# A change to a kernel

A Trainium2 kernel in raw Bass. Each change is traced through the code before it is run; then its result is given, and at the end why.

## The inputs

From the reference program:

~~~python
kernel_name = 'mk_perceiver_d1_seqx_r4_7f30c4'
~~~

The reference program's inputs, by name, type and shape:

~~~text
x: float32 [16, 64, 256]
ctx_1024: float32 [16, 1024, 256]
L0_xattn_cos: float32 [1024, 32]
L0_xattn_sin: float32 [1024, 32]
L0_xattn_ln_lat_g: float32 [256]
L0_xattn_ln_lat_b: float32 [256]
L0_xattn_ln_ctx_g: float32 [256]
L0_xattn_ln_ctx_b: float32 [256]
L0_xattn_Wq: float32 [256, 1024]
L0_xattn_Wkv: float32 [256, 2048]
L0_xattn_Wo: float32 [1024, 256]
L0_xattn_bo: float32 [256]
L0_attn_Wqkv: float32 [768, 256]
L0_attn_bqkv: float32 [768]
L0_attn_Wout: float32 [256, 256]
L0_attn_bout: float32 [256]
L0_attn_proj: float32 [16, 16, 64]
L0_ffn_Wg: float32 [256, 8]
L0_ffn_W1: float32 [8, 256, 1024]
L0_ffn_b1: float32 [8, 1024]
L0_ffn_W2: float32 [8, 1024, 256]
L0_ffn_b2: float32 [8, 256]
~~~

## The kernel

This version passes the check below. Parts that the changes do not touch are left out, as marked.

~~~python
from contextlib import ExitStack
import numpy as np
import concourse.bass as bass
from concourse import mybir
F32 = mybir.dt.float32
F32R = mybir.dt.float32r
U32 = mybir.dt.uint32
I32 = mybir.dt.int32
ALU = mybir.AluOpType
ACT = mybir.ActivationFunctionType
P = 128
B, N, D = 16, 64, 256
S = 1024
H, DH = 16, 64
HALF = DH // 2
INNER = H * DH
KC = D // P
PAIRS = H // 2
ST = S // P
TOK = B * N
TT = TOK // P
STEPS = B * PAIRS
QUADS = STEPS // 4
HT = ST // 2
HALF_S = S // 2
TILES = B * ST
# ... lines 27 to 31 left out
FT = F // P
E = 8
TOPK = 2
ROWS = P
# ... lines 36 to 40 left out
AH, AD, AM = 16, 16, 64
# ... lines 42 to 44 left out
def build(nc, x, ctx_1024, cos, sin, lat_g, lat_b, ctx_g, ctx_b, Wq, Wkv, Wo, bo, Wqkv, bqkv, Wout, bout, proj,
          Wg, W1, b1, W2, b2, out):
    with ExitStack() as ctx:
        def sem(name):
            return ctx.enter_context(nc.semaphore(name))
        def sb(name, shape, dt=F32, scope=ctx):
            return scope.enter_context(nc.sbuf_tensor(name, shape, dt))
        ident = sb("ident", [P, P])
# ... lines 53 to 68 stand in the diff
        feat_w = sb("feat_w", [P, 2, P])
        with ExitStack() as middle:
            vbd = sb("vbd", [P, 2, AH, 2 * (AD + 1)], F32, middle)
        h_lo_0 = sb("h_lo_0", [P, 2 * AH * 2 * (AD + 1)], F32R)
# ... lines 73 to 75 left out
        before = sb("before", [P, TT + 1, E])
# ... lines 77 to 79 left out
        xattn = ctx.enter_context(ExitStack())
        wk_hi = sb("wk_hi", [P, KC, INNER], F32R, xattn)
        wk_lo = sb("wk_lo", [P, KC, INNER], F32R, xattn)
        wv = sb("wv", [P, KC, INNER], F32, xattn)
        ctab = sb("ctab", [P, S], F32, xattn)
        stab = sb("stab", [P, S], F32, xattn)
        ct = sb("ct", [P, 3, 2, KC, HALF_S], F32R, xattn)
# ... lines 87 to 93 stand in the diff
            vec_rows = sb("vec_rows", [4 * KC, P], F32, first)
            xl_st6 = sb("xl_st6", [P, TT, 6], F32, first)
            xl_mom = sb("xl_mom", [P, TT, 2], F32, first)
            xl_vpe = sb("xl_vpe", [P, TT], F32, first)
            xl_sum = sb("xl_sum", [P, TT], F32, first)
            xl_rsd = sb("xl_rsd", [P, TT], F32, first)
            xl_nmr = sb("xl_nmr", [P, TT], F32, first)
            sb("between", [P, 1312 + S], F32, first)
            wq_raw = sb("wq_raw", [P, KC, INNER], F32, first)
            sb("between_2", [P, KC, INNER], F32, first)
            latT = sb("latT", [P, KC, TOK], F32, first)
        zt = sb("zt", [P, KC, 512], F32, xattn)
        lsum = sb("lsum", [P, 4 * N], F32, xattn)
        o_part = sb("o_part", [P, 4 * N], F32, xattn)
        kw = sb("kw", [P, 2, S], F32, xattn)
# ... lines 109 to 116 stand in the diff
        wqkv_raw = raw[:, 1, 0:6]
        lin = ctx.enter_context(ExitStack())
        with ExitStack() as middle:
# ... lines 120 to 182 left out
        w2_hi, w2_lo, h_lo = (w2_hi_0, w2_hi_1), (w2_lo_0, w2_lo_1), (h_lo_0, h_lo_1)
        xs = sb("xs", [P, XB, D + 2], F32, lin)
# ... lines 185 to 190 stand in the diff
        psK, psS = flat[:, 0:1024], flat[:, 1024:2048]
# ... lines 192 to 198 stand in the diff
        bias_ld, lsum_ld = sem("bias_ld"), sem("lsum_ld")
        bias_ps, bias_done, wv_done = sem("bias_ps"), sem("bias_done"), sem("wv_done")
        vec2_ld, wout_ld, misc_ld, b2_ld, proj_ld = (sem(n) for n in ("vec2_ld", "wout_ld", "misc_ld", "b2_ld", "proj_ld"))
# ... lines 202 to 205 left out
        fill_done, fill_st, scattered, prefix_done, rank_ps, count_done, slot_done, group_done, chosen = (
            sem(n) for n in ("fill_done", "fill_st", "scattered", "prefix_done", "rank_ps", "count_done", "slot_done", "group_done", "chosen"))
# ... lines 208 to 214 stand in the diff
        f_ps, f_done, am_ps, am_done, c_ps, rec_done, att_done = (sem(n) for n in ("f_ps", "f_done", "am_ps", "am_done", "c_ps", "rec_done", "att_done"))
        b1_done = sem("b1_done")
        den_done, attT_ps, attT_done, w_ps, x1b_done, x2_done = (sem(n) for n in ("den_done", "attT_ps", "attT_done", "w_ps", "x1b_done", "x2_done"))
        xfT_ps, xfT_done, logit_ps, logit_done = (sem(n) for n in ("xfT_ps", "xfT_done", "logit_ps", "logit_done"))
        top_done, gap_done, gap_exp, gate_done = (sem(n) for n in ("top_done", "gap_done", "gap_exp", "gate_done"))
        second_done = sem("second_done")
# ... lines 221 to 227 stand in the diff
        latT_ps, latT_done, latT_dve = sem("latT_ps"), sem("latT_done"), sem("latT_dve")
# ... lines 229 to 236 stand in the diff
        z_ps, zt_done, o_ps, o_half, o_sum, o_done = (
            sem(n) for n in ("z_ps", "zt_done", "o_ps", "o_half", "o_sum", "o_done"))
        part_hi_done, part_lo_done, h_split = sem("part_hi_done"), sem("part_lo_done"), sem("h_split")
        y_ps, y_done, bo_ld, x2_ld, xbo_done = (sem(n) for n in ("y_ps", "y_done", "bo_ld", "x2_ld", "xbo_done"))
        def wait(eng, s, count):
            if count > 0:
                eng.wait_ge(s, count)
        def there(j):
            return 0 <= j < STEPS
        def due(j, first):
            return j >= first and (j - first) % 4 == 0 and (j - first) // 4 < QUADS
        def expert_of(eng, g):
            return eng.value_load(group_expert[0:1, g:g + 1], min_val=0, max_val=E - 1)
        def tile_at(n):
            return n // HT % 3, n % HT
        def half_of(j):
            return 2 * (j // PAIRS) + j % 4 // 2
        def pairs_of(j):
            return [j % PAIRS // 4 * 4 + j % 2 * 2 + a for a in range(2)]
# ... lines 256 to 262 stand in the diff
            return raw[:, 1, g % 2 * 4 + f // 2, f % 2 * ROWS:(f % 2 + 1) * ROWS]
        def h_bank(g, f):
            return bank[:, (0, 1, 3)[(g * FT // 2 + f // 2) % 3], f % 2 * ROWS:(f % 2 + 1) * ROWS]
        def xs_bank(g):
            return bank[:, 2 if g else 4]
# ... lines 268 to 274 stand in the diff
            return wq_part(p_lo, n)
        def lat_parts(part):
            return xc[:, 2, part].rearrange("p t d -> p (t d)").rearrange("p (k n) -> p k n", k=KC)
# ... lines 278 to 285 left out
        def _(sp):
# ... lines 287 to 302 left out
            sp.dma_start(wk_raw[:], kv[:, :, 0:INNER]).then_inc(wk_ld, 16)
            sp.dma_start(wv[:], kv[:, :, INNER:2 * INNER]).then_inc(wv_ld, 16)
            sp.dma_start(w_last[:], Wkv[D - 1, INNER:2 * INNER].partition_broadcast(P)).then_inc(w_last_ld, 16)
            sp.dma_start(g_last[:], ctx_g[D - 1:D].partition_broadcast(P)).then_inc(w_last_ld, 16)
# ... lines 307 to 318 stand in the diff
                for h in range(2):
                    sp.dma_start(wout_raw[:, r, h * P:(h + 1) * P].rearrange("p (g d) -> p g d", d=AD),
                                 Wout[r * P:(r + 1) * P, :].rearrange("p (g h d) -> p h g d", h=2, d=AD)[:, h]).then_inc(wout_ld, 16)
# ... lines 322 to 345 stand in the diff
                if j >= 0 and j % 4 == 0 and j // PAIRS + 2 < B:
                    n, f = j // PAIRS, j % PAIRS // 4
                    done = n * ST + (f + 1) * HT
                    sp.wait_ge(xT_ps, done)
                    sp.wait_ge(x_lo_done, done)
# ... lines 351 to 358 stand in the diff
                    sp.wait_ge(x_lo_done, TILES - 2 * ST + (i + 1) * HT)
                    sp.wait_ge(xT_ps, TILES - 2 * ST + (i + 1) * HT)
# ... lines 361 to 372 stand in the diff
                    sp.dma_start(wo[:, half], Wo.rearrange("(g p) n -> p g n", p=P)[:, half]).then_inc(wo_ld, 16)
            sp.wait_ge(ku_done, 2 * STEPS)
            sp.dma_start(v_bias[:], bqkv[2 * D:3 * D].partition_broadcast(P)).then_inc(misc_ld, 16)
# ... lines 376 to 394 left out
            def rows_in(g):
                at = sp.value_load(group_at[0:1, g:g + 1], min_val=0, max_val=E * TOK)
# ... lines 397 to 428 left out
        def _(pool):
            pool.memset(ident[:], 1.0).then_inc(ident_done, 1)
            pool.wait_ge(ident_done, 1)
            pool.affine_select(out=ident[:], in_=ident[:], compare_op=ALU.is_equal, fill=0.0, base=0,
# ... lines 433 to 436 left out
            pool.wait_ge(consts_done, 1)
# ... lines 438 to 449 stand in the diff
                pool.wait_ge(xl_stats, (c + 1) * TT // 2)
                pool.tensor_tensor(xl_vpe[:, t], xl_mom[:, t, 1], eps, ALU.add).then_inc(xl_var, 1)
                pool.wait_ge(xl_var, 3 * c + 1)
                pool.tensor_tensor(xl_sum[:, t], xl_vpe[:, t], eps, ALU.mult).then_inc(xl_var, 1)
                pool.wait_ge(xl_var, 3 * c + 2)
                pool.tensor_tensor(xl_vpe[:, t], xl_sum[:, t], xl_mom[:, t, 1], ALU.add).then_inc(xl_var, 1)
# ... lines 456 to 545 left out
        def _(act):
# ... lines 547 to 553 stand in the diff
                for k in range(1 if t < TT // 2 else KC):
                    last = act.activation(latT[:, k, t * P:(t + 1) * P], lat_bank(t, k), ACT.Identity,
                                          bias=vecs[:, 1, k:k + 1], scale=vecs[:, 0, k:k + 1])
# ... lines 557 to 571 stand in the diff
                        act.wait_ge(z_ps, 4 * n + 3 + c)
                        wait(act, o_ps, n)
# ... lines 574 to 585 stand in the diff
                    if t == 0 and j + 5 >= 3 * HT:
                        h = (j + 5) // HT - 3
                        act.wait_ge(z_ps, h // 2 * PAIRS + h % 2 * 2 + 6)
                    act.copy(xc[:, n, 0, t, 0:D - 1], raw[:, (j + 5) // ST % 2, (j + 5) % ST, 0:D - 1]).then_inc(x_hi_done, 1)
                if due(j, 7):
                    n = (j - 7) // 4
                    act.wait_ge(o_ps, n + 1)
                    wait(act, o_done, n)
                    act.copy(o_part[:], psO[1]).then_inc(o_half, 1)
# ... lines 595 to 603 stand in the diff
                act.wait_ge(q_ps, PAIRS * c + g + 1)
                act.copy(qo[:, g, c * 512:(c + 1) * 512], q_bank(g, c)).then_inc(q_act, 1)
            def latents_high(u):
                act.wait_ge(latT_done, TT // 2 + u + 1)
                act.copy(lat_part(0, u), latT[:, :, (TT // 2 + u) * P:(TT // 2 + u + 1) * P]).then_inc(part_hi_done, 1)
# ... lines 609 to 649 left out
            def weights_turned(n):
                act.wait_ge(lw_ps, n + 1)
                w, c = (woutT, n) if n < 2 else (wqkvT, n - 2)
# ... lines 653 to 659 stand in the diff
                if STEPS - 5 <= j <= STEPS:
                    weights_turned(j - STEPS + 7)
            def turned(t):
                act.wait_ge(xnT_ps, t + 1)
                act.copy(xnT[:, t % 2].rearrange("p k c -> p (k c)"), bank[:, 5, 0:D]).then_inc(xnT_done, 1)
# ... lines 665 to 751 left out
        def _(dve):
# ... lines 753 to 770 left out
            for t in range(2):
                dve.tensor_scalar(xl[:, t], xl[:, t], xl_mom[:, t, 0:1], xl_rsd[:, t:t + 1], ALU.subtract, ALU.mult).then_inc(xl_norm, 1)
            dve.wait_ge(vec_done, 1)
            for u in range(TT // 2):
                dve.wait_ge(latT_ps, u + 1)
                dve.tensor_scalar(latT[:, 1, u * P:(u + 1) * P], lat_bank(u, 1), vecs[:, 0, 1:2], vecs[:, 1, 1:2], ALU.mult, ALU.add).then_inc(latT_dve, 1)
# ... lines 777 to 795 stand in the diff
                    b, t = n // ST, n % ST
                    if t % HT == 0:
                        dve.wait_ge(ctx_ld[b % 2 * 2 + t // HT], 16 * (b // 2 + 1))
                    dve.bn_stats(bst[:, n % 2], raw[:, b % 2, t]).then_inc(bn_done, 1)
            def moments_taken(j):
                if ST <= j + 10 and there(j + 10):
                    i = j % 2
                    dve.wait_ge(bn_done, j + 11)
                    dve.bn_aggr(mv[:, i], bst[:, i]).then_inc(stats_done, 1)
            def clamped(j):
                if there(j):
                    dve.wait_ge(exp_done, j + 1)
                    dve.tensor_scalar(pr[:], pr[:], LOW, HIGH, ALU.max, ALU.min).then_inc(clamp_done, 1)
# ... lines 809 to 847 stand in the diff
                keys_turned(j, 0)
# ... lines 849 to 854 stand in the diff
                    dve.wait_ge(ctx_ld[t // HT], 16)
                    dve.wait_ge(xl_nmr_done, 2 * (t // HT) + 2)
                dve.bn_stats(xl_st6[:, t], raw[:, 0, t]).then_inc(bn_done, 1)
                dve.wait_ge(bn_done, t + 1)
                dve.bn_aggr(xl_mom[:, t], xl_st6[:, t]).then_inc(stats_done, 1)
# ... lines 860 to 862 left out
            def latents_low(u):
                dve.wait_ge(part_hi_done, PAIRS // 2 + u + 1)
                dve.tensor_tensor(lat_part(1, u), latT[:, :, (TT // 2 + u) * P:(TT // 2 + u + 1) * P], lat_part(0, u).bitcast(F32),
                                  ALU.subtract).then_inc(part_lo_done, 1)
# ... lines 867 to 869 left out
            for j in range(-8, -2):
                step(j)
                if j >= -6:
# ... lines 873 to 879 stand in the diff
            query_weights_low(2)
            query_weights_low(3)
            def moments(c, t):
                dve.bn_stats(st6[:, c, t], raw[:, 0, t]).then_inc(l_bn[c], 1)
                dve.wait_ge(l_bn[c], t + 1)
                dve.bn_aggr(mom[:, c, t], st6[:, c, t]).then_inc(l_stats[c], 1)
            def normalise(c, t):
# ... lines 887 to 891 left out
                dve.tensor_scalar(to, raw[:, 0, t], mom[:, c, t, 0:1], rsd[:, c, t:t + 1], ALU.subtract, ALU.mult).then_inc(xn_done[c], 1)
            def projected(t):
                dve.wait_ge(y_ps, t + 1)
                dve.tensor_tensor(raw[:, 0, t], y_bank(t), raw[:, 0, t], ALU.add).then_inc(y_done, 1)
                dve.wait_ge(y_done, t + 1)
                moments(0, t)
# ... lines 898 to 904 stand in the diff
                    last = dve.tensor_tensor(vbd[rows, t % 2, :, at:at + AD], bank[rows, 6, 0:D].rearrange("p (h d) -> p h d", h=AH),
                                             v_bias[rows, :].rearrange("p (h d) -> p h d", h=AH), ALU.add)
# ... lines 907 to 981 left out
            for j in range(STEPS):
# ... lines 983 to 988 left out
                if j == 3:
                    dve.wait_ge(bias_ps, 1)
                    dve.wait_ge(bias_done, 2)
                    value_weights(0)
                    value_weights(1)
# ... lines 994 to 1007 stand in the diff
                ranks = iota[:, 0:n].unsqueeze(2).to_broadcast([P, n, E])
                dve.tensor_tensor(n_over[:], rows_of.unsqueeze(2).to_broadcast([P, E, k]), thresholds[:].unsqueeze(1).to_broadcast([P, E, k]),
                                  op).then_inc(count_done, 1)
                dve.wait_ge(count_done, done + 1)
                dve.tensor_reduce(n_exp[:, 0], n_over[:], mybir.AxisListType.X, ALU.add).then_inc(count_done, 1)
# ... lines 1013 to 1169 left out
        def _(pe):
            pe.wait_ge(ident_done, 2)
            pe.wait_ge(crep_done, 1)
            for f in range(2):
                for t in range(ST):
# ... lines 1175 to 1181 stand in the diff
                else:
                    pe.wait_ge(xl_norm_act, t - 1)
                if t == 0:
                    pe.wait_ge(tab_done, 2)
                    pe.wait_ge(vec_done, 1)
# ... lines 1187 to 1191 left out
            def scores(j):
                if there(j):
                    pe.wait_ge(kr_done, j + 1)
                    wait(pe, exp_done, j)
                    at = j // PAIRS * N
                    for t in range(HT):
                        for a, g in enumerate(pairs_of(j)):
                            for c in range(2):
                                cols = slice(a * 512 + t * P + c * N, a * 512 + t * P + (c + 1) * N)
                                for h in range(2):
                                    rows = slice(h * DH, (h + 1) * DH)
# ... lines 1203 to 1205 left out
            def keys(j):
                if there(j):
                    h = half_of(j)
                    for a, g in enumerate(pairs_of(j)):
                        w = slice(g * P, (g + 1) * P)
                        wait(pe, ku_done, 2 * (j - 1) + a + 1)
                        if a == 0:
                            pe.wait_ge(ct_lo_done, HT * (h + 1))
                        parts = [(l, r, k) for k in range(KC) for l, r in ((wk_hi, 0), (wk_hi, 1), (wk_lo, 0))]
                        for m, (l, r, k) in enumerate(parts):
                            last = pe.matmul(psK[:, a * 512:(a + 1) * 512], l[:, k, w], ct[:, h % 3, r, k], start=(m == 0), stop=(m == len(parts) - 1))
                        last.then_inc(k_ps, 1)
# ... lines 1218 to 1224 stand in the diff
                        last = pe.transpose(psT[:, k * P:(k + 1) * P], raw[:, j // ST % 2, j % ST, k * P:(k + 1) * P], ident[:])
                    last.then_inc(xT_ps, 1)
            def sums(j):
                if there(j):
                    h, c = j // 2, j % 2
                    n, f, i = h // 2, h % 2, h % 2
                    slot_ = (h // 4 * 2 + f) % 3
                    cols = slice(c * P, (c + 1) * P)
                    pe.wait_ge(p_lo_done, 2 * h + 2)
                    pe.wait_ge(x_lo_done, HT * (h // 4 * 2 + f + 1))
                    if f == 0:
                        wait(pe, zt_done, 2 * (n - 1) + c + 1)
                    if j == 0:
                        pe.wait_ge(consts_done, 1)
                        pe.wait_ge(q_act, 2 * PAIRS - 1)
                    if slot_ == 2:
# ... lines 1241 to 1247 stand in the diff
                if due(j, 7):
                    n = (j - 7) // 4
# ... lines 1250 to 1263 stand in the diff
                        for k in range(KC):
                            for r in range(2):
# ... lines 1266 to 1272 stand in the diff
                keys(j + 2)
                outputs(j)
                sums(j - 2)
                if j in (STEPS - 2, STEPS - 1):
                    project_heads(j - STEPS + 2, 0, PAIRS)
# ... lines 1278 to 1280 left out
            def queries(g, c):
# ... lines 1282 to 1294 left out
                else:
                    pe.wait_ge(part_lo_done, g // 2 + 5)
                    w = slice(g % 2 * P, (g % 2 + 1) * P)
                    parts = [(l, r, k) for k in range(KC) for l, r in ((wq_high(g // 2), 0), (wq_high(g // 2), 1), (wq_low(g // 2), 0))]
                    for m, (l, r, k) in enumerate(parts):
# ... lines 1300 to 1313 stand in the diff
            for g in range(7):
# ... lines 1315 to 1338 left out
            def weights_turned(n):
# ... lines 1340 to 1346 left out
                for k in range(KC):
                    w, c = (wout_raw, n) if n < 2 else (wqkv_raw, n - 2)
                    last = pe.transpose(psT[:, k * P:(k + 1) * P], w[:, c, k * P:(k + 1) * P], ident[:])
                last.then_inc(lw_ps, 1)
            def late_turns(j):
# ... lines 1352 to 1358 stand in the diff
                    if due(j, 7):
                        pe.wait_ge(o_sum, (j - 7) // 4 * 2 + 1)
                    weights_turned(j - STEPS + 7)
            def project_heads(t, first, end):
                if first == 0 and t == 0:
                    pe.wait_ge(ku_done, 2 * STEPS)
# ... lines 1365 to 1408 left out
            def features(t):
# ... lines 1410 to 1417 left out
                for x_ in range(4):
                    for r in range(4):
                        rows = slice(r * HALF, (r + 1) * HALF)
                        last = pe.matmul(bank[:, r, x_ * P:(x_ + 1) * P], feat_w[rows, x_ % 2], qkT[rows, t % 2, x_], start=True, stop=True)
                last.then_inc(f_ps, 1)
            def products(t):
                pe.wait_ge(f_done, 2 * (t + 1))
                for g in range(APAIRS):
                    for b in range(2):
                        for h in range(2):
                            rows, cols = slice(h * AM, (h + 1) * AM), slice(b * N, (b + 1) * N)
# ... lines 1429 to 1568 left out
            def rows_out_parts(g, first, end):
# ... lines 1570 to 1573 left out
                for f in range(first, end):
                    if f == FT // 2:
                        pe.wait_ge(h_split, 4 * (g - EARLY + 1))
                    rows = slice(f * ROWS, (f + 1) * ROWS)
# ... lines 1578 to 1616 left out
~~~

## The check

Each version is built for the chip and then run in the instruction-level simulator with its race detector on. The run must end, and the outputs must be finite and agree with the reference within bounds. A version can fail by a data race, a semaphore race, a deadlock, NaN or inf, wrong values, a read of memory that it has not written, or a refusal by the build. The simulator fills memory that was never written with NaN and refuses most reads of bytes that still belong to an earlier tile.

## Change 1, to the kernel above

~~~diff
--- before.py
+++ after.py
@@ -53,16 +53,19 @@
         consts = sb("consts", [P, 8])
         vecs = sb("vecs", [P, 4, KC])
         bcol = sb("bcol", [P, KC, HALF])
-        kbias = sb("kbias", [P, PAIRS])
+        l_parts = sb("l_parts", [P, 4])
         g_last = sb("g_last", [P, 1])
         bst = sb("bst", [P, 2, 6])
         mv = sb("mv", [P, 2, 2])
         ve = sb("ve", [P, 2])
         rstd = sb("rstd", [P, 2])
+        shift = sb("shift", [P, 2])
         raw = sb("raw", [P, 2, ST, D])
         fill = sb("fill", [P, D + 2])
         wout_raw = sb("wout_raw", [P, KC, D])
         bo_all = sb("bo_all", [P, D])
+        with ExitStack() as turning:
+            ctf = sb("ctf", [P, KC, P], F32, turning)
         bout_all = sb("bout_all", [P, D])
         vec_rows2 = sb("vec_rows2", [E * FT + 4, P])
         vecs2 = sb("vecs2", [P, E * FT + 4])
@@ -87,7 +90,7 @@
         xc = sb("xc", [P, 3, 2, HT, D], F32R, xattn)
         with ExitStack() as first:
             w_last = sb("w_last", [P, INNER], F32, first)
-            bias_rows = sb("bias_rows", [P, 512], F32, first)
+            bias_rows = sb("bias_rows", [DH, 512], F32, first)
             crep = sb("crep", [P, 2, ST, P], F32, first)
             wk_raw = sb("wk_raw", [P, KC, INNER], F32, first)
             cs_raw = sb("cs_raw", [P, 2, ST, HALF], F32, first)
@@ -109,8 +112,8 @@
         kr = sb("kr", [P, 2, S], F32, xattn)
         ksw = sb("ksw", [P, 2, S], F32, xattn)
         pr = sb("pr", [P, S], F32, xattn)
-        p_hi = sb("p_hi", [P, 2, HT, 512], F32R, xattn)
-        p_lo = sb("p_lo", [P, 2, HT, 512], F32R, xattn)
+        p_hi = sb("p_hi", [P, 2, 2, HT, D], F32R, xattn)
+        p_lo = sb("p_lo", [P, 2, 2, HT, D], F32R, xattn)
         xl = raw[:, 1]
         qo = sb("qo", [P, PAIRS, TOK], F32, xattn)
         xattn.close()
@@ -185,6 +188,7 @@
         gb2 = sb("gb2", [P, 2, D], F32, lin)
         ys = sb("ys", [P, 2, D], F32, lin)
         x_slots = nc.dram_tensor("x_slots", [E * TOK + ROWS, D + 2], F32, kind="Internal").ap()
+        l_rows = nc.dram_tensor("l_rows", [2, 2, P], F32, kind="Internal").ap()
         acc = out.rearrange("b n d -> (b n) d")
         bank = ctx.enter_context(nc.psum_tensor("bank", [P, 8, 512], F32))
         flat = bank[:].rearrange("p a b -> p (a b)")
@@ -192,7 +196,6 @@
         psZ, psT, psO = (bank[:, 4], bank[:, 6]), bank[:, 5], (bank[:, 5, D:D + 4 * N], bank[:, 7, 0:4 * N])
         heads = bank[:, 2:4].rearrange("p h (t n) -> p h t n", n=N)
         heads_by_tile, pr_by_head = bank[:, 2:4].rearrange("p h (t c) -> p h t c", c=P), pr[:].rearrange("p (t h c) -> p h t c", h=2, c=P)
-        pr_parts = pr[:].rearrange("p (t c) -> p t c", c=P)
         wq_ld, wk_ld, wv_ld, wo_ld, cs_ld, vec_ld, w_last_ld = (sem(n) for n in ("wq_ld", "wk_ld", "wv_ld", "wo_ld", "cs_ld", "vec_ld", "w_last_ld"))
         x_ld = [sem(f"x_ld{i}") for i in range(2)]
         ctx_ld = [sem(f"ctx_ld{i}") for i in range(4)]
@@ -208,7 +211,7 @@
         slot_step, count_ps = sem("slot_step"), sem("count_ps")
         no_done = sem("no_done")
         lin_consts, feat_w_zero, mask_done = sem("lin_consts"), sem("feat_w_zero"), sem("mask_done")
-        vbd_zero, vbd_ones = sem("vbd_zero"), sem("vbd_ones")
+        vbd_ones = sem("vbd_ones")
         lw_ps, lw_done = sem("lw_ps"), sem("lw_done")
         l_bn, l_stats, l_var, l_rstd, xn_done = ([sem(f"{n}{c}") for c in range(2)] for n in ("l_bn", "l_stats", "l_var", "l_rstd", "xn_done"))
         xnT_ps, xnT_done, v_ps, v_done, qk_ps, qk_done = (sem(n) for n in ("xnT_ps", "xnT_done", "v_ps", "v_done", "qk_ps", "qk_done"))
@@ -221,7 +224,7 @@
         pick_done = sem("pick_done")
         xs_ps, xsT_done, h_ps, relu_done, e_ps, gb2_done, ys_done = (
             sem(n) for n in ("xs_ps", "xsT_done", "h_ps", "relu_done", "e_ps", "gb2_done", "ys_done"))
-        vec_ps, vec_done = sem("vec_ps"), sem("vec_done")
+        vec_done = sem("vec_done")
         ident_done, consts_done = sem("ident_done"), sem("consts_done")
         xl_bn, xl_stats, xl_var, xl_rstd, xl_norm = sem("xl_bn"), sem("xl_stats"), sem("xl_var"), sem("xl_rstd"), sem("xl_norm")
         xl_nmr_done, xl_norm_act = sem("xl_nmr_done"), sem("xl_norm_act")
@@ -229,8 +232,9 @@
         wk_hi_done, wk_lo_done = sem("wk_hi_done"), sem("wk_lo_done")
         crep_done, tab_ps, tab_done = sem("crep_done"), sem("tab_ps"), sem("tab_done")
         q_ps, q_act = sem("q_ps"), sem("q_act")
-        bn_done, stats_done, var_done, rstd_done, xhat_done = sem("bn_done"), sem("stats_done"), sem("var_done"), sem("rstd_done"), sem("xhat_done")
-        xT_ps, ct_hi_done, ct_lo_done, x_hi_done, x_lo_done = sem("xT_ps"), sem("ct_hi_done"), sem("ct_lo_done"), sem("x_hi_done"), sem("x_lo_done")
+        bn_done, stats_done, var_done, rstd_done, shift_done, xhat_done = (
+            sem(n) for n in ("bn_done", "stats_done", "var_done", "rstd_done", "shift_done", "xhat_done"))
+        xT_ps, ctf_done, ct_hi_done, ct_lo_done, x_hi_done, x_lo_done = sem("xT_ps"), sem("ctf_done"), sem("ct_hi_done"), sem("ct_lo_done"), sem("x_hi_done"), sem("x_lo_done")
         k_ps, kw_done, ku_done, kr_done = sem("k_ps"), sem("kw_done"), sem("ku_done"), sem("kr_done")
         sw_ld = [sem(f"sw_ld{i}") for i in range(2)]
         s_ps, exp_done, clamp_done, p_hi_done, p_lo_done = sem("s_ps"), sem("exp_done"), sem("clamp_done"), sem("p_hi_done"), sem("p_lo_done")
@@ -256,7 +260,7 @@
         def last_key(h):
             return h // 2 * PAIRS + 5 + h % 2 * 2
         def step_part(whole, j):
-            return whole[:, j // 2 % 2].rearrange("p t (h q c) -> p (t h) q c", h=2, q=2)[:, :, j % 2]
+            return whole[:, j // 2 % 2, j % 2].rearrange("p t c -> p (t c)")
         def quad_cols(n):
             return n // 2 * N, n % 2 * 4
         def hT(g, f):
@@ -268,7 +272,7 @@
         def lat_bank(t, k):
             return bank[:, ((7, 6, 5, 4), (0, 1, 2, 3))[k][t] if t < TT // 2 else 7 - t % 2, k * P:(k + 1) * P]
         def wq_part(whole, n):
-            return whole[:, 1].rearrange("p t d -> p (t d)").rearrange("p (k n) -> p k n", k=KC)[:, :, n * 2 * P:(n + 1) * 2 * P]
+            return whole[:, 1].rearrange("p q t d -> p (q t d)").rearrange("p (k n) -> p k n", k=KC)[:, :, n * 2 * P:(n + 1) * 2 * P]
         def wq_high(n):
             return wq_part(p_hi, n)
         def wq_low(n):
@@ -307,12 +311,6 @@
             sp.wait_ge(latT_ps, TT)
             context(1, 0)
             context(1, 1)
-            sp.wait_ge(bias_done, 1)
-            for g in range(PAIRS):
-                row, at = g // 4 * HALF, g % 4 * P
-                sp.dma_start(kbias[:, g:g + 1], bias_rows[row:row + 1, at:at + P].rearrange("o (p e) -> o p e", e=1)).then_inc(bias_ld, 16)
-            for i in range(2):
-                sp.dma_start(wv[P - 1:P, KC - 1, i * 512:(i + 1) * 512], bias_rows[HALF * (2 + i):HALF * (2 + i) + 1, :]).then_inc(bias_ld, 16)
             sp.wait_ge(fill_done, 2)
             sp.dma_start(x_slots[E * TOK:, :], fill[:]).then_inc(fill_st, 16)
             for r in range(KC):
@@ -322,24 +320,27 @@
             sp.dma_start(vec_rows2[0:E * FT, :], b1.rearrange("e (f p) -> (e f) p", p=P)).then_inc(vec2_ld, 16)
             sp.dma_start(vec_rows2[E * FT:, :], bqkv[0:2 * D].rearrange("(r p) -> r p", p=P)).then_inc(vec2_ld, 16)
             sp.dma_start(wg[:], Wg.rearrange("(k p) e -> p k e", p=P)).then_inc(misc_ld, 16)
-            sp.wait_ge(feat_w_zero, 1)
-            for h in range(AH):
-                r = h % 8 * AD
-                sp.dma_start(feat_w[r:r + AD, h // 8, h % 2 * AM:(h % 2 + 1) * AM], proj[h]).then_inc(proj_ld, 16)
             def step(j):
-                if due(j, 6):
-                    n = (j - 6) // 4
-                    sp.wait_ge(zt_done, 2 * n + 2)
-                    wait(sp, o_done, n)
-                    for h in range(2):
-                        of = zt[P - 1:P, KC - 1, h * 4 * N:(h + 1) * 4 * N]
-                        sp.dma_start(lsum[h * DH:(h + 1) * DH, :], of.unsqueeze(1).to_broadcast([1, DH, 4 * N])).then_inc(lsum_ld, 16)
                 if there(j + 2):
                     i = j % 2
                     sp.wait_ge(kw_done, 2 * (j + 3))
                     for r in range(4):
                         to, of = r * HALF, (r ^ 1) * HALF
                         sp.dma_start(ksw[to:to + HALF, i], kw[of:of + HALF, i]).then_inc(sw_ld[i], 16)
+                if due(j, 6):
+                    n = (j - 6) // 4
+                    sp.wait_ge(zt_done, 2 * n + 2)
+                    wait(sp, o_done, n)
+                    sp.dma_start(l_parts[:], zt[P - 1:P, KC - 1].rearrange("o (p e) -> o p e", e=4)).then_inc(lsum_ld, 16)
+                if due(j, 7):
+                    n = (j - 7) // 4
+                    sp.wait_ge(o_sum, 2 * n + 2)
+                    sp.dma_start(l_rows.rearrange("q h (p e) -> (q h p) e", e=4), l_parts[:]).then_inc(lsum_ld, 16)
+                if due(j, 8):
+                    n = (j - 8) // 4
+                    sp.wait_ge(lsum_ld, 64 * n + 32)
+                    for h in range(2):
+                        sp.dma_start(lsum[h * DH:(h + 1) * DH, :].rearrange("p (q c) -> p q c", q=2), l_rows[:, h].partition_broadcast(DH)).then_inc(lsum_ld, 16)
                 if there(j):
                     o = j % 2 * N
                     sp.dma_start(x_slots[j * N:(j + 1) * N, :], fill[o:o + N, :]).then_inc(fill_st, 16)
@@ -351,8 +352,17 @@
                     context(n + 2, f)
             for j in range(-2, 0):
                 step(j)
-            for j in range(STEPS + 4):
+            sp.wait_ge(bias_done, 1)
+            for i in range(2):
+                sp.dma_start(wv[P - 1:P, KC - 1, i * 512:(i + 1) * 512], bias_rows[HALF * i:HALF * i + 1, :]).then_inc(bias_ld, 16)
+            for j in range(STEPS + 5):
                 step(j)
+                if ST <= j < ST + AH:
+                    h = j - ST
+                    r = h % 8 * AD
+                    if h == 0:
+                        sp.wait_ge(feat_w_zero, 1)
+                    sp.dma_start(feat_w[r:r + AD, h // 8, h % 2 * AM:(h % 2 + 1) * AM], proj[h]).then_inc(proj_ld, 16)
                 if j in (STEPS - 14, STEPS - 12):
                     i = (j - STEPS + 14) // 2
                     half = slice(i * TT // 2, (i + 1) * TT // 2)
@@ -361,12 +371,14 @@
                     sp.dma_start(raw[:, 0, half], x.rearrange("b n d -> (b n) d").rearrange("(t p) d -> p t d", p=P)[:, half]).then_inc(x2_ld, 16)
                 if j == STEPS - 13:
                     sp.dma_start(bo_all[:], bo.partition_broadcast(P)).then_inc(bo_ld, 16)
-                    sp.dma_start(bout_all[:], bout.partition_broadcast(P)).then_inc(bo_ld, 16)
                 if j in (STEPS - 9, STEPS - 6):
                     i = (j - STEPS + 9) // 3
                     sp.wait_ge(x_lo_done, TILES - ST + 3 * (i + 1))
                     sp.wait_ge(xT_ps, TILES - ST + 3 * (i + 1))
                     sp.dma_start(wqkv_raw[:, 3 * i:3 * i + 3], Wqkv.rearrange("(r p) c -> p r c", p=P)[:, 3 * i:3 * i + 3]).then_inc(wqkv_ld[i], 16)
+                if j == STEPS - 7:
+                    sp.wait_ge(ct_lo_done, TILES)
+                    sp.dma_start(bout_all[:], bout.partition_broadcast(P)).then_inc(bo_ld, 16)
                 if j in (STEPS - 5, STEPS - 4):
                     half = slice((j - STEPS + 5) * PAIRS // 2, (j - STEPS + 6) * PAIRS // 2)
                     sp.wait_ge(z_ps, STEPS - PAIRS)
@@ -438,12 +450,12 @@
             pool.memset(feat_w[:], 0.0).then_inc(feat_w_zero, 1)
             pool.memset(cvec[:, 0:1], -0.5)
             pool.memset(cvec[:, 1:2], EPS)
-            pool.memset(vbd[:], 0.0).then_inc(vbd_zero, 1)
-            pool.wait_ge(vbd_zero, 1)
+            pool.memset(vbd[:], 0.0).then_inc(vbd_ones, 1)
+            pool.wait_ge(vbd_ones, 1)
             for b in range(2):
                 at = b * (AD + 1) + AD
                 pool.memset(vbd[b * N:(b + 1) * N, :, :, at:at + 1], 1.0).then_inc(vbd_ones, 1)
-                pool.wait_ge(vbd_ones, b + 1)
+                pool.wait_ge(vbd_ones, b + 2)
             for c in range(2):
                 t = slice(c * TT // 2, (c + 1) * TT // 2)
                 eps = consts[:, 3:4].to_broadcast([P, TT // 2])
@@ -547,7 +559,7 @@
             for f, tab in enumerate((ctab, stab)):
                 act.wait_ge(tab_ps, f + 1)
                 act.copy(tab[:], (psK, psS)[f]).then_inc(tab_done, 1)
-            act.wait_ge(vec_ps, 1)
+            act.wait_ge(tab_ps, 3)
             act.copy(vecs[:].rearrange("p v k -> p (v k)"), psZ[0][:, 0:4 * KC]).then_inc(vec_done, 1)
             def lat_turned(t):
                 act.wait_ge(latT_ps, t + 1)
@@ -557,15 +569,22 @@
                 last.then_inc(latT_done, 1)
             def key_weights(k):
                 act.wait_ge(wk_ld, 16)
-                act.activation(wk_hi[:, k], wk_raw[:, k], ACT.Identity, scale=vecs[:, 2, k:k + 1]).then_inc(wk_hi_done, 1)
+                act.copy(wk_hi[:, k], wk_raw[:, k]).then_inc(wk_hi_done, 1)
             def biases():
                 act.wait_ge(bias_ps, 1)
-                act.copy(bias_rows[:], bank[:, 4, :]).then_inc(bias_done, 1)
+                act.copy(bias_rows[:], bank[0:DH, 4, :]).then_inc(bias_done, 1)
             def step(j):
                 if there(j):
                     act.wait_ge(s_ps, j + 1)
                     wait(act, p_lo_done, j)
                     act.activation(pr_by_head, heads_by_tile, ACT.Exp, scale=SCALE).then_inc(exp_done, 1)
+                if there(j + 9) and j + 9 >= ST:
+                    i = (j + 9) % 2
+                    x_ = raw[:, (j + 9) // ST % 2, (j + 9) % ST]
+                    act.wait_ge(shift_done, j + 10 - ST)
+                    if j + 9 == ST:
+                        act.wait_ge(xhat_done, ST)
+                    act.activation(x_, x_, ACT.Identity, bias=shift[:, i:i + 1], scale=rstd[:, i:i + 1]).then_inc(xhat_done, 1)
                 for c in range(KC):
                     if due(j, 5 + c):
                         n = (j - 5 - c) // 4
@@ -574,12 +593,12 @@
                         if n == 0:
                             act.wait_ge(wv_done, 2)
                         if c == KC - 1:
-                            wait(act, lsum_ld, 32 * n)
+                            wait(act, lsum_ld, 64 * n)
                         act.copy(zt[:, c], psZ[c]).then_inc(zt_done, 1)
                 if there(j):
                     act.wait_ge(clamp_done, j + 1)
                     wait(act, z_ps, j // 2 * 2 - 2)
-                    act.copy(step_part(p_hi, j), pr_parts).then_inc(p_hi_done, 1)
+                    act.copy(step_part(p_hi, j), pr[:]).then_inc(p_hi_done, 1)
                 if there(j + 5):
                     n, t = tile_at(j + 5)
                     act.wait_ge(xhat_done, j + 6)
@@ -595,9 +614,14 @@
                 if there(j + 8):
                     n, t = tile_at(j + 8)
                     act.wait_ge(xT_ps, j + 9)
+                    wait(act, ct_lo_done, j + 8)
+                    for k in range(KC):
+                        last = act.activation(ctf[:, k], psT[:, k * P:(k + 1) * P], ACT.Identity, bias=vecs[:, 3, k:k + 1], scale=vecs[:, 2, k:k + 1])
+                    last.then_inc(ctf_done, 1)
                     if t == 0 and j + 8 >= 3 * HT:
                         act.wait_ge(k_ps, 2 * last_key((j + 8) // HT - 3) + 2)
-                    act.copy(ct[:, n, 0, :, t * P:(t + 1) * P], psT[:, 0:D].rearrange("p (k c) -> p k c", k=KC)).then_inc(ct_hi_done, 1)
+                    act.wait_ge(ctf_done, j + 9)
+                    act.copy(ct[:, n, 0, :, t * P:(t + 1) * P], ctf[:]).then_inc(ct_hi_done, 1)
                 if j >= STEPS - 8:
                     late_turns(j)
             def queries(g, c):
@@ -653,7 +677,7 @@
                 act.copy(w[:, :, c * P:(c + 1) * P], psT[:, 0:D].rearrange("p (k c) -> p k c", k=KC)).then_inc(lw_done, 1)
             def late_turns(j):
                 if j == STEPS - 8:
-                    act.wait_ge(vec_ps, 2)
+                    act.wait_ge(tab_ps, 4)
                     act.copy(vecs2[:], psT[:, 0:E * FT + 4]).then_inc(vec_done, 1)
                 if j in (STEPS - 7, STEPS - 6):
                     weights_turned(j - STEPS + 7)
@@ -777,19 +801,24 @@
             def key_weights(k):
                 dve.wait_ge(wk_ld, 16)
                 dve.wait_ge(wk_hi_done, k + 1)
-                dve.scalar_tensor_tensor(out=wk_lo[:, k], in0=wk_raw[:, k], scalar=vecs[:, 2, k:k + 1], in1=wk_hi[:, k].bitcast(F32),
-                                         op0=ALU.mult, op1=ALU.subtract).then_inc(wk_lo_done, 1)
+                dve.tensor_tensor(wk_lo[:, k], wk_raw[:, k], wk_hi[:, k].bitcast(F32), ALU.subtract).then_inc(wk_lo_done, 1)
             def value_weights(k):
                 rows = slice(0, P if k == 0 else P - 1)
                 dve.scalar_tensor_tensor(out=wv[rows, k], in0=wv[rows, k], scalar=vecs[rows, 2, k:k + 1], in1=w_last[rows, :],
                                          op0=ALU.mult, op1=ALU.subtract).then_inc(wv_done, 1)
             def normalised(j):
-                if there(j + 9):
+                if 0 <= j + 9 < ST:
                     n = j + 9
                     dve.wait_ge(rstd_done, n + 1)
-                    mean, scale = (xl_mom[:, n, 0:1], xl_rsd[:, n:n + 1]) if n < ST else (mv[:, n % 2, 0:1], rstd[:, n % 2:n % 2 + 1])
-                    x_ = raw[:, n // ST % 2, n % ST]
-                    dve.tensor_scalar(x_, x_, mean, scale, ALU.subtract, ALU.mult).then_inc(xhat_done, 1)
+                    dve.tensor_scalar(raw[:, 0, n], raw[:, 0, n], xl_mom[:, n, 0:1], xl_rsd[:, n:n + 1], ALU.subtract, ALU.mult).then_inc(xhat_done, 1)
+            def shifts(j):
+                if ST <= j + 9 and there(j + 9):
+                    i = (j + 9) % 2
+                    dve.wait_ge(rstd_done, j + 10)
+                    if j + 9 >= ST + 2:
+                        dve.wait_ge(xhat_done, j + 8)
+                    dve.scalar_tensor_tensor(out=shift[:, i:i + 1], in0=mv[:, i, 0:1], scalar=-1.0, in1=rstd[:, i:i + 1],
+                                             op0=ALU.mult, op1=ALU.mult).then_inc(shift_done, 1)
             def counted(j):
                 if ST <= j + 10 and there(j + 10):
                     n = j + 10
@@ -809,39 +838,41 @@
             def outputs(j):
                 if due(j, 7):
                     n = (j - 7) // 4
-                    at, g = quad_cols(n)
                     dve.wait_ge(o_half, n + 1)
                     dve.tensor_tensor(o_part[:], psO[0], o_part[:], ALU.add).then_inc(o_sum, 1)
-                    dve.wait_ge(lsum_ld, 32 * (n + 1))
-                    dve.reciprocal(lsum[:], lsum[:]).then_inc(o_sum, 1)
-                    dve.wait_ge(o_sum, 2 * n + 2)
+                    dve.wait_ge(lsum_ld, 64 * n + 16)
+                    dve.reciprocal(l_parts[:], l_parts[:]).then_inc(o_sum, 1)
+            def divided(j):
+                if due(j, 9):
+                    n = (j - 9) // 4
+                    at, g = quad_cols(n)
+                    dve.wait_ge(o_sum, 2 * n + 1)
+                    dve.wait_ge(lsum_ld, 64 * n + 64)
                     dve.tensor_tensor(qo[:, g:g + 4, at:at + N], o_part[:].rearrange("p (g n) -> p g n", n=N),
                                       lsum[:].rearrange("p (g n) -> p g n", n=N), ALU.mult).then_inc(o_done, 1)
             def weights_low(j):
                 if there(j):
                     dve.wait_ge(p_hi_done, j + 1)
                     wait(dve, z_ps, j // 2 * 2 - 2)
-                    dve.tensor_tensor(step_part(p_lo, j), pr_parts, step_part(p_hi, j).bitcast(F32), ALU.subtract).then_inc(p_lo_done, 1)
+                    dve.tensor_tensor(step_part(p_lo, j), pr[:], step_part(p_hi, j).bitcast(F32), ALU.subtract).then_inc(p_lo_done, 1)
             def keys_turned(j, a):
                 if there(j + 2):
-                    i, f, g = j % 2, (j + 2) % 4 // 2, pairs_of(j + 2)[a]
+                    i, f = j % 2, (j + 2) % 4 // 2
                     cols, places = slice(a * 512, (a + 1) * 512), slice(f * HALF_S, (f + 1) * HALF_S)
                     dve.wait_ge(k_ps, 2 * (j + 2) + a + 1)
                     if a == 0:
                         wait(dve, s_ps, j + 1)
-                    dve.scalar_tensor_tensor(out=kw[:, i, cols], in0=psK[:, cols], scalar=kbias[:, g:g + 1], in1=stab[:, places],
-                                             op0=ALU.add, op1=ALU.mult).then_inc(kw_done, 1)
-                    dve.scalar_tensor_tensor(out=kr[:, i, cols], in0=psK[:, cols], scalar=kbias[:, g:g + 1], in1=ctab[:, places],
-                                             op0=ALU.add, op1=ALU.mult).then_inc(ku_done, 1)
+                    dve.tensor_tensor(kw[:, i, cols], psK[:, cols], stab[:, places], ALU.mult).then_inc(kw_done, 1)
+                    dve.tensor_tensor(kr[:, i, cols], psK[:, cols], ctab[:, places], ALU.mult).then_inc(ku_done, 1)
             def context_low(j):
                 if there(j + 8):
                     n, t = tile_at(j + 8)
                     cols = slice(t * P, (t + 1) * P)
                     dve.wait_ge(ct_hi_done, j + 9)
-                    dve.tensor_tensor(ct[:, n, 1, :, cols], psT[:, 0:D].rearrange("p (k c) -> p k c", k=KC),
-                                      ct[:, n, 0, :, cols].bitcast(F32), ALU.subtract).then_inc(ct_lo_done, 1)
+                    dve.tensor_tensor(ct[:, n, 1, :, cols], ctf[:], ct[:, n, 0, :, cols].bitcast(F32), ALU.subtract).then_inc(ct_lo_done, 1)
             def step(j):
                 normalised(j)
+                shifts(j)
                 counted(j)
                 moments_taken(j)
                 clamped(j)
@@ -849,6 +880,7 @@
                 weights_low(j)
                 keys_turned(j, 1)
                 outputs(j)
+                divided(j)
                 context_low(j)
             for t in range(ST):
                 if t % HT == 0:
@@ -873,7 +905,6 @@
                     latents_low(j + 6)
             query_weights_low(0)
             dve.wait_ge(tab_done, 2)
-            dve.wait_ge(bias_ld, 160)
             step(-2)
             query_weights_low(1)
             step(-1)
@@ -898,7 +929,7 @@
             def values(t):
                 if t == 0:
                     dve.wait_ge(misc_ld, 32)
-                    dve.wait_ge(vbd_ones, 2)
+                    dve.wait_ge(vbd_ones, 3)
                 dve.wait_ge(v_ps, t + 1)
                 for b in range(2):
                     rows, at = slice(b * N, (b + 1) * N), b * (AD + 1)
@@ -994,14 +1025,16 @@
                 if STEPS - 10 <= j < STEPS - 2:
                     t = j - STEPS + 10
                     if t == 0:
-                        dve.wait_ge(bo_ld, 32)
+                        dve.wait_ge(bo_ld, 16)
                         dve.wait_ge(x2_ld, 32)
                     dve.tensor_tensor(raw[:, 0, t], raw[:, 0, t], bo_all[:], ALU.add).then_inc(xbo_done, 1)
             dve.wait_ge(xbo_done, TT)
             projected(0)
             projected(1)
             normalise(0, 0)
+            divided(STEPS + 1)
             outputs(STEPS + 3)
+            divided(STEPS + 5)
             constants()
             def group_experts(rows_of, thresholds, op, first, n, done, early=None):
                 k = TOK // ROWS
@@ -1175,7 +1208,7 @@
                     last = pe.transpose((psK, psS)[f][:, t * P:(t + 1) * P], crep[:, f, t], ident[:])
                 last.then_inc(tab_ps, 1)
             pe.wait_ge(vec_ld, 64)
-            pe.transpose(psZ[0][:, 0:4 * KC], vec_rows[:], ident[0:4 * KC, 0:4 * KC]).then_inc(vec_ps, 1)
+            pe.transpose(psZ[0][:, 0:4 * KC], vec_rows[:], ident[0:4 * KC, 0:4 * KC]).then_inc(tab_ps, 1)
             def turn_lat(t):
                 if t < 2:
                     pe.wait_ge(xl_norm, t + 1)
@@ -1218,7 +1251,7 @@
             def turn_context(j):
                 if there(j):
                     pe.wait_ge(xhat_done, j + 1)
-                    wait(pe, ct_lo_done, j)
+                    wait(pe, ct_hi_done, j)
                     if due(j - 8, 7):
                         pe.wait_ge(o_sum, (j - 15) // 4 * 2 + 1)
                     for k in range(KC):
@@ -1241,7 +1274,7 @@
                         pe.wait_ge(consts_done, 2)
                     parts = [(t, l, r) for t in range(HT) for l, r in ((0, p_hi), (1, p_hi), (0, p_lo))]
                     for m, (t, l, r) in enumerate(parts):
-                        last = pe.matmul(psZ[c], xc[:, slot_, l, t, cols], r[:, i, t], start=(f == 0 and m == 0), stop=(f == 1 and m == len(parts) - 1),
+                        last = pe.matmul(psZ[c], xc[:, slot_, l, t, cols], r[:, i, :, t], start=(f == 0 and m == 0), stop=(f == 1 and m == len(parts) - 1),
                                          skip_group_check=True)
                     last.then_inc(z_ps, 1)
             def outputs(j):
@@ -1250,14 +1283,14 @@
                     pe.wait_ge(zt_done, 2 * n + 2)
                     wait(pe, o_sum, 2 * n - 1)
                     if j + 7 < TILES:
-                        pe.wait_ge(ct_lo_done, j + 8)
+                        pe.wait_ge(ct_hi_done, j + 8)
                     else:
                         pe.wait_ge(lw_done, min(j - STEPS + 7, 8))
                     if j == STEPS + 3:
                         pe.wait_ge(xnT_done, 1)
                     if n == 0:
                         pe.wait_ge(wv_done, 2)
-                        pe.wait_ge(bias_ld, 160)
+                        pe.wait_ge(bias_ld, 32)
                         pe.wait_ge(q_act, 2 * PAIRS)
                     for i in range(4):
                         g = quad_cols(n)[1] + i
@@ -1266,7 +1299,7 @@
                                 rows = slice(r * DH, (r + 1) * DH)
                                 for h in range(2):
                                     last = pe.matmul(psO[r][h * DH:(h + 1) * DH, i * N:(i + 1) * N], wv[rows, k, g * P + h * DH:g * P + (h + 1) * DH],
-                                                     zt[rows, k, (h * 4 + i) * N:(h * 4 + i + 1) * N], start=(k == 0), stop=(k == KC - 1))
+                                                     zt[rows, k, (i // 2 * 4 + h * 2 + i % 2) * N:(i // 2 * 4 + h * 2 + i % 2 + 1) * N], start=(k == 0), stop=(k == KC - 1))
                     last.then_inc(o_ps, 1)
             def step(j):
                 scores(j)
@@ -1300,14 +1333,12 @@
                         last = pe.matmul(q_bank(g, 1), l[:, k, w], lat_parts(r)[:, k], start=(m == 0), stop=(m == len(parts) - 1))
                 last.then_inc(q_ps, 1)
             def biases():
-                pe.wait_ge(wk_ld, 16)
                 pe.wait_ge(wv_ld, 16)
                 pe.wait_ge(vec_done, 2)
                 pe.wait_ge(latT_done, TT // 2)
                 for k in range(KC):
-                    for c in range(4):
-                        w = (wk_raw, wv)[c // 2][:, k, c % 2 * 512:(c % 2 + 1) * 512]
-                        last = pe.matmul(bank[c * HALF:(c + 1) * HALF, 4, :], bcol[:, k], w, start=(k == 0), stop=(k == KC - 1))
+                    for c in range(2):
+                        last = pe.matmul(bank[c * HALF:(c + 1) * HALF, 4, :], bcol[:, k], wv[:, k, c * 512:(c + 1) * 512], start=(k == 0), stop=(k == KC - 1))
                 last.then_inc(bias_ps, 1)
             for t in range(TT // 2):
                 turn_lat(t)
@@ -1352,7 +1383,7 @@
                 if j == STEPS - 8:
                     pe.wait_ge(ct_lo_done, TILES)
                     pe.wait_ge(vec2_ld, 32)
-                    pe.transpose(psT[:, 0:E * FT + 4], vec_rows2[:], ident[0:E * FT + 4, 0:E * FT + 4]).then_inc(vec_ps, 1)
+                    pe.transpose(psT[:, 0:E * FT + 4], vec_rows2[:], ident[0:E * FT + 4, 0:E * FT + 4]).then_inc(tab_ps, 1)
                 if j in (STEPS - 7, STEPS - 6):
                     weights_turned(j - STEPS + 7)
                 if STEPS - 5 <= j <= STEPS:
~~~

### Trace

1. Hunks in order.
- Tensors: `kbias` becomes `l_parts`, `shift` is added, and `ctf` sits in a closed scope under `bout_all`.
- `bias_rows` shrinks to 64 partitions; `p_hi`/`p_lo` become `[P, 2, 2, HT, D]`.
- `l_rows` (DRAM) is added.
- `pr_parts`, `vbd_zero` and `vec_ps` go; `shift_done` and `ctf_done` come.
- `step_part` and `wq_part` take new layouts.
- sp: the kbias DMAs go, the wv bias rows and proj move, the sum path runs through `l_parts`, `l_rows` and `lsum`, and `bout_all` loads later.
- Pool: `vbd_ones` counts three.
- act: plain `wk_hi`, normalisation for tiles 8 and up, and `ctf`.
- dve: `shifts`, `divided`, and keys without bias.
- PE: `ct_hi_done` waits, a `[2, 256]` moving operand, new zt columns, and biases for wv only.

2. Space and overlay. `ctf` is 2*128*4 = 1024 bytes and `bout_all` is 256*4 = 1024, at the same address. Can the load of `bout_all` hit live `ctf`? sp does `wait_ge(ct_lo_done, TILES)` first. The last `context_low` (j=119) increments to 128, and it waited for the act copy that also reads `ctf`. Closed. The other growth is a few bytes.

3. `bo_ld`. dve waits 16 at j=118. The second DMA needs `ct_lo_done` 128, which dve produces only in step 119, after that wait. So only `bo_all` can supply the 16. Closed. Readers of `bout_all` and their wait for 32 are left out; the printed lines show neither.

4. First-scope overlay. `w_last` holds bytes 0-4095, `bias_rows` 4096-6143, `crep` 6144-14335, `wk_raw` 14336-22527. Over them lie `zt`, `lsum`+`o_part`, `kw` and `kr`. The sizes per partition are unchanged.
- Does the later `bias_rows` read meet `o_part` or `lsum`? `o_part` is written after `o_ps` 1, and PE waited `bias_ld` 32 (two DMAs) for that. `lsum` is written after `o_sum` 2, later still.
- `kr` over `wk_raw`: PE no longer reads `wk_raw`, so the removed dve wait for 160 is not needed for it. `wk_hi` and `wk_lo` feed the first keys matmul, ahead of `k_ps` 1; their PE wait is left out.

5. Bias rows. PE writes partitions 0-31 and 32-63 of bank 4; act copies 64 partitions; sp reads partitions 0 and 32. `value_weights(1)` leaves partition 127 alone. Consistent.

6. Key algebra. Before, the weights were scaled by `vecs[:, 2]` and the bias product added. Now `ctf` is psT times `vecs[:, 2]` plus `vecs[:, 3]`, against plain weights. The value path still uses raw xhat in `xc`. The order of `vecs` is taken from its use by the old scaling; the same sum results.

7. Normalisation on act. First trip: j=-1, tile 8, waits `shift_done` 1 and `xhat_done` 8. dve supplies the first 8 and act the rest, so the increments are ordered. Slot reuse of `shift`: for tile 10 (j=1) dve waits `xhat_done` 9, so tile 8 is done. Tile 127 is the same with 126.
- Could `rstd` for tile n be overwritten before act reads tile n-2? The writer is left out, but it needs `stats_done` n+1, from dve step n-10. dve step n-11 ended with `context_low`, waiting on `ct_hi_done`, which act increments after its xhat of tile n-2 in the same step. Ordered even without a direct wait; for the reads after writes, `rstd_done` and `shift_done` supply the semaphores.

8. `ctf` and psT. Act waits `ct_lo_done` j+8 before writing tile j+8, and `ctf_done` j+9 before reading it. PE refills psT after `ct_hi_done` j, which follows both activations out of psT. Bank 5 also holds psO[0]: the page "PSUM — Partial Sum Buffer" makes any two engines on one bank and quadrant a collision. At step 7 PE waits `ct_hi_done` 15, so tile 14 has left the bank. Tile 15's transpose waits `o_sum` 1, so dve has read psO[0] before act reads tile 15. dve no longer reads psT. No cycle: tile 14 is act step 6.

9. Weights layout. pr is flat (t, h, c) with 4*2*128. The new slot half is t*256 + h*128 + c. Operand `r[:, i, :, t]` runs q*256 + h*128 + c, 512 columns for bank 4 or 6. PE then reads column block `i//2*4 + h*2 + i%2`; for i=3, h=1 that is 7, i.e. q=1, h=1, a=1. Agrees. The operand has dims [P,2,256] against a [P,512] output; the element counts agree, and the Trainium skill does not forbid it.

10. Query weights in slot 1. Step 2 now fills floats 0-1023 instead of alternate 128-blocks, so it also covers columns 896-1023 of k=0, the weights of g=7. Is `queries(7, 1)` finished? Act's copy in step 2 follows clamp, exp and `scores(2)` on PE. dve makes `query_weights_low(3)` before its step 0, and PE needs it. If the query is issued before `scores(2)`, in-order matmuls close it. The PE schedule is left out, so this stays open.

11. Sum path, n=0. The sp step 6 DMA fills `l_parts` (16); dve inverts in step 7 after 16, `o_sum` 2. sp stores to `l_rows` (32); sp step 8 waits 32 and loads two halves (64). dve step 9 multiplies. Flat order: row (q h p) with 4 elements is flat q*256+h*128; `lsum` column is q*128+c, equal to i*64+n. Values agree.
- Reuse: zt c=1 of round n waits `lsum_ld` 64n, so the next first DMA starts only after all earlier ones land; the wait for 64n+16 has one meaning. `l_parts` is overwritten after its store landed, `l_rows` after its loads, and `lsum` after `o_done` n.

12. Tail. n=31: sp steps 130, 131, 132, within `range(STEPS + 5)`. dve runs `divided(129)` (n=30), `outputs(131)`, `divided(133)` (n=31). sp step 130 waits `o_done` 31, given by `divided(129)`. act's zt at 130 waits 1984 = 64*31, from sp step 128, which needs only `outputs(127)`. Now `projected(0)` runs with `o_done` at 30 (`divided(125)`), not 31. Tokens of tiles 0 and 1 need only early rounds; PE's exact wait is left out. No printed cycle.

13. Counts. `tab_ps` gets 1, 2, then 3 and 4 from PE alone, matching act's 3 and 4. `vbd_ones` reaches 1, 2, 3, with waits 1, b+2 and 3. The 16 proj DMAs at j=8 to 23 keep their total. The slot that `wq_part` divides still holds 2048 floats. All close.

14. Weighing. No printed line gives a certain fault. Open are the left-out reader of `bout_all`, the place of `queries(7, 1)` and the wait in `project_heads`. The riskiest new access is the act read of `rstd`, closed by `dve.wait_ge(ct_hi_done, j + 9)`. The forecast is a pass.

Verdict before the run: it passes the check (chance of passing: 72 in 100).

### Result

The version passed the check. It also gave the right result on a Trainium2 chip.

## Why change 1 passed

A near version deadlocked:

~~~text
DeadlockException: Deadlock detected!
simulate(): machine quiescent with 53 timeline(s) still parked — deadlock:
  core 0 I-10157: parked on SemWait { wait: SyncWait { sync_type: semaphore, id: 245, ant_name: Some("o_half"), wait_mode: sem_ge_imm, wait_value: Some(32), wait_reg: None }, receive_overhead_ns: 7 }
  core 0 I-1219: parked on SemWait { wait: SyncWait { sync_type: semaphore, id: 247, ant_name: Some("o_done"), wait_mode: sem_ge_imm, wait_value: Some(31), wait_reg: None }, receive_overhead_ns: 0 }
[cut]
~~~

From that version to this one:

~~~diff
--- before.py
+++ after.py
@@ -1033,4 +1033,5 @@
             projected(1)
             normalise(0, 0)
+            divided(STEPS + 1)
             outputs(STEPS + 3)
             divided(STEPS + 5)
~~~

The easiest place to break is the tail. The step loop ends at j=127, so its last `divided` that does anything is j=125 (n=29), which leaves `o_done` at 30. The call `divided(STEPS + 1)` is j=129: (129-9)/4 = 30, so it supplies increment 31. It stands before `outputs(STEPS + 3)`, whose first wait is `dve.wait_ge(o_half, n + 1)` with n=31, so 32. On the act side that increment follows `act.wait_ge(o_ps, n + 1)` and `wait(act, o_done, n)`, so it needs `o_done` 31. The sp tail needs 31 too, in `wait(sp, o_done, n)` at j=130.

The near version lacks only that call. Its message shows `o_half` parked at 32, which fits dve in `outputs(STEPS + 3)`, and `o_done` parked at 31, likely act or sp. `divided(STEPS + 5)` comes behind the parked dve wait and serves n=31, so round 30 is never divided. The rule comes from the code and the message: a wait needs its increment issued before the same queue blocks on what depends on it. The call also takes round 30 out of `o_part` before act refills it.

The trace in hindsight. The forecast was right. Step 12 decided it: it placed `divided(129)` before `outputs(131)` and named it as the source of `o_done` 31 for sp. It did not name act's own wait for 31 ahead of `o_half` 32, the other half of the near version's cycle. Steps 3, 4, 10 and 12 rested partly on left-out lines: the readers of `bout_all`, the PE wait for `wk_hi` and `wk_lo`, the place of `queries(7, 1)`, and the wait in `project_heads`. The pass settles these for the simulated run. Step 14 ranked the `rstd` read as the riskiest access, while the run of the near version points to the tail.

To carry over. When a stage is moved later in a software pipeline, list the rounds that its loop still serves and check that each remaining round has a tail call, placed before any wait on the same queue that depends on that round.
